# A change to a kernel

A Trainium2 kernel in raw Bass for eight cores. Each change is traced through the code before it is run; then its result is given, and at the end why.

## The inputs

From the reference program:

~~~python
kernel_name = 'mk_macaron_d1_jaxref_1024_7c04f3'
~~~

The reference program's inputs, by name, type and shape, before any split over the cores:

~~~text
L0_attn_x: float32 [16, 2048, 1024]
L0_attn_Wq: float32 [1024, 1024]
L0_attn_Wk: float32 [1024, 1024]
L0_attn_Wv: float32 [1024, 1024]
L0_attn_Wproj: float32 [1024, 1024]
L0_attn_lq1: float32 [64]
L0_attn_lk1: float32 [64]
L0_attn_lq2: float32 [64]
L0_attn_lk2: float32 [64]
L0_ffn_Wq: float32 [1024, 1024]
L0_ffn_bq: float32 [1024]
L0_ffn_Wk: float32 [1024, 1024]
L0_ffn_bk: float32 [1024]
L0_ffn_Wv: float32 [1024, 1024]
L0_ffn_bv: float32 [1024]
L0_ffn_Wr: float32 [1024, 16]
L0_ffn_br: float32 [16]
L0_ffn_Wo: float32 [256, 1024]
L0_ffn_bo: float32 [1024]
~~~

## The kernel

This version passes the check below. Parts that the changes do not touch are left out, as marked.

~~~python
import itertools
import math
import numpy as np
import ml_dtypes
import concourse.bass as bass
import concourse.mybir as mybir
from concourse.bass_utils import run_bass_kernel_spmd
F32 = mybir.dt.float32
BF16 = mybir.dt.bfloat16
U32 = mybir.dt.uint32
AF = mybir.ActivationFunctionType
ALU = mybir.AluOpType
AX = mybir.AxisListType
S = 2048
D = 1024
NT = 16
# ... lines 17 to 19 left out
NH = 8
FK = 4
FDH = 64
# ... lines 23 to 25 left out
LAMBDA_INIT = 0.8 - 0.6 * math.exp(-0.3 * 4)
# ... lines 27 to 49 left out
class Order:
    def __init__(self):
        self.count = {}
        self.at = None
    def on(self, sem):
        self.count[sem.name] = self.count.get(sem.name, 0) + 1
        self.at = (sem, self.count[sem.name])
        return sem, 1
class Mem:
    def __init__(self, nc):
# ... lines 60 to 76 left out
        sbuf = lambda n, s, d: nc.alloc_sbuf_tensor(n, list(s), d).ap()
# ... lines 78 to 88 left out
        self.wo = sbuf("wo", [128, 2048], BF16)
        self.pt = sbuf("pt", [128, 2048], BF16)
        self.zstrip = sbuf("zstrip", [128, NT * 256], BF16)
        self.zmom = sbuf("zmom", [128, 2 * NT * 6 + 64 + 32], F32)
        self.qkrstd = self.zmom[:, 256:288]
        self.stats = sbuf("stats", [128, 304], F32)
        self.rowbuf = sbuf("rowbuf", [128, 16], F32)
        self.cosb_bf = sbuf("cosb_bf", [128, NT * 32], BF16)
        self.sinb_bf = sbuf("sinb_bf", [128, NT * 32], BF16)
# ... lines 98 to 107 stand in the diff
        self.pwide = [ps[:, i * 1024:(i + 1) * 1024] for i in range(4)]
        self.psc = self.pwide[1:4]
        self.lneps_col = self.c32[:, 0:1]
        self.rmseps_col = self.c32[:, 1:2]
        self.neglam_col = self.c32[:, 2:3]
        self.lnomli_col = self.c32[:, 3:4]
        self.pcol = self.c32[:, 4:5]
        self.mr_col = self.c32[:, 5:6]
        self.ones16 = self.c32[:, 16:32]
        st = self.stats
        self.ln_mr, self.ln_lv, self.ln_r = (st[:, c0:c0 + 16] for c0 in (104, 120, 288))
        self.ln_bn = [st[:, 80:92], st[:, 92:104]]
        self.ln_mv = st[:, 32:64]
        mv = self.ln_mv.rearrange("p (t s) -> p t s", s=2)
        self.ln_mu, self.ln_var = mv[:, :, 0], mv[:, :, 1]
        vs = self.vstrips.bitcast(F32)
        self.acc = (self.scr2, vs[:, 0:1024])
        col = lambda a, n=1: self.sm[:, a:a + n]
# ... lines 126 to 143 stand in the diff
        self.qsel = self.qk_strm[:, 0:4096]
        self.ksel = self.qk_strm[:, 4096:8192]
        self.v_rows = (self.vprod, self.vprod2)
        self.ln_slots = (self.vprod2[:, 0:D], self.vprod[:, 0:D])
        self.ln_first_slots = [self.qk_strm[:, i * D:(i + 1) * D] for i in range(8)]
        scr12 = self.scr12.bitcast(BF16)
        self.p_ffn = ([scr12[:, i * 1024:(i + 1) * 1024] for i in range(4)] + [self.pt[:, 0:1024], self.pt[:, 1024:2048]],
# ... lines 151 to 156 stand in the diff
        self.z_turned = [self.qk_strm[:, 6144 + i * 1024:7168 + i * 1024] for i in range(2)]
        self.p_core = [scr12[:, i * 1024:(i + 1) * 1024] for i in range(4)] + [
            self.qk_strm[:, 4096 + i * 1024:5120 + i * 1024] for i in range(2)]
# ... lines 160 to 169 left out
        self.d_wr = a("d_wr")
# ... lines 171 to 182 left out
        self.dve = a("dve")
        self.act = a("act")
        self.pool = a("pool")
# ... lines 186 to 191 stand in the diff
            self.route[n] = a("r_" + n)
        self.wpair = a("wpair")
        self.fq, self.fq_ev, self.vinit, self.fv, self.fv_ev = a("fq"), a("fq_ev"), a("vinit"), a("fv"), a("fv_ev")
        self.fs, self.fe, self.fa, self.ff, self.fo, self.fr = a("fs"), a("fe"), a("fa"), a("ff"), a("fo"), a("fr")
        self.ap, self.ap_copy, self.ap_sq, self.ap_ms, self.ap_rs = a("ap"), a("ap_copy"), a("ap_sq"), a("ap_ms"), a("ap_rs")
        self.ap_norm, self.ap_cos, self.ap_sin, self.ap_rope = a("ap_norm"), a("ap_cos"), a("ap_sin"), a("ap_rope")
        self.wv = a("wv")
        self.av, self.av_ones, self.av_ev = a("av"), a("av_ones"), a("av_ev")
        self.cs, self.ce, self.cm, self.ca, self.cf = a("cs"), a("ce"), a("cm"), a("ca"), a("cf")
        self.c_rec, self.c_t1, self.c_bn, self.c_norm = a("c_rec"), a("c_t1"), a("c_bn"), a("c_norm")
        self.cz_var, self.cz_rs = a("cz_var"), a("cz_rs")
# ... lines 203 to 208 left out
    def ln2_turned(self, tt):
        if tt >= 9:
            return self.reg_a.rearrange("p (c t) -> p c t", c=NC)[:, :, tt * 128:(tt + 1) * 128]
        at = self.pt[:, (tt - 7) * 1024:(tt - 6) * 1024] if tt >= 7 else self.values(NT - 1 - tt)[:, 0:1024]
        return at.rearrange("p (c t) -> p c t", c=NC)
    def ln_input(self, L, i):
        tt = ln_tile(L, i)
        return self.x_early[tt - EARLY_FROM] if L == 3 and tt >= EARLY_FROM else self.x_tile(tt)
    def x_tile(self, tt):
        return self.x_res[:, tt * D:(tt + 1) * D]
GROUP = 4
FFN_BLOCKS = [(hp, qt, kt) for qt in range(NT) for hp in range(2) for kt in range(NT)]
# ... lines 221 to 233 stand in the diff
    if d == 0:
        return b + 1
# ... lines 236 to 243 stand in the diff
    return blocks[n * GROUP:(n + 1) * GROUP]
CORE_RING = [("scores", 0), ("scores", 1), ("scores", 2)]
for _n in range(0, CORE_GROUPS, 2):
    CORE_RING += [("scores", _m) for _m in (_n + 3, _n + 4) if _m < CORE_GROUPS]
    CORE_RING += [("out", quarter_before(_i)) for _m in (_n - 1, _n) for _i in tiles_from(_m)
                  if quarter_before(_i) is not None]
CORE_RING += [("out", quarter_before(_i)) for _i in tiles_from(CORE_GROUPS - 1) if quarter_before(_i) is not None]
LATE_QUARTERS = range(sum(kind == "out" for kind, _ in CORE_RING), QUARTERS)
# ... lines 252 to 265 left out
def rstd_count(L, tt):
    return sum(len(g) for g in LN_GROUPS[:L]) + sum(lo <= tt for lo, hi in LN_GROUPS[L])
# ... lines 268 to 277 left out
def ln_tile(L, i):
    if L % 3 == 2:
        return QT_ORDER[i]
    return NEXT_ORDER[i] if L == 3 else i
def pe_program(t, k):
    for b in range(NB):
        pe_router(t, k, 2 * b)
        pe_ffn(t, k, b, 0)
        pe_attn_qkv(t, k, b)
# ... lines 287 to 296 stand in the diff
            rstd = k.ln_r[:, tt:tt + 1].broadcast_to([128, 16])
            for half in range(2):
# ... lines 299 to 306 stand in the diff
        i.then_inc(k.s_mean, 1)
    t.wait_ge(k.s_mr, R + 1)
    t.matmul(small[0:16, 0:1], k.ones16, k.mr_col, start=True, stop=True).then_inc(k.s_mean, 1)
# ... lines 310 to 323 stand in the diff
        return k.ln2_turned(lo)[:, ch, :]
    if lo >= 9:
        return k.reg_a[:, ch * S + lo * 128:ch * S + hi * 128]
    return k.big_b.rearrange("p (t c) -> p t c", t=NT)[:, NT - hi:NT - lo, ch * 128:(ch + 1) * 128][:, ::-1, :]
def pe_ffn_qkv(t, k, f, L):
    second = f % 2
    for u, (w, hp, qb) in enumerate(itertools.product(range(2), range(2), range(4))):
        if qb == 0:
            t.wait_ge(k.wpair, 4 * f + 2 * w + hp + 1)
# ... lines 333 to 349 left out
        if u == 6:
# ... lines 351 to 354 left out
            i.then_inc(k.route["bias"], 1)
# ... lines 356 to 368 left out
    for tt in range(NT):
# ... lines 370 to 388 left out
def pe_ffn_out(t, k, f, i):
# ... lines 390 to 392 left out
    for half in range(2):
        cols = slice(half * 512, (half + 1) * 512)
# ... lines 395 to 398 left out
def pe_ffn_attn(t, k, f):
    n0 = FFN_GROUPS * f
    def scores(n):
# ... lines 402 to 404 left out
        for j, hi in itertools.product(range(GROUP), range(2)):
            hp, qt, kt = blocks[j]
# ... lines 407 to 414 left out
        for j, (hp, qt, kt) in enumerate(group_blocks(FFN_BLOCKS, n)):
# ... lines 416 to 446 left out
    f, L = 2 * b, 3 * b + 1
# ... lines 448 to 459 left out
        tt, w = u // 3, u % 3
# ... lines 461 to 478 left out
def core_released(t, k, b, at):
# ... lines 480 to 483 left out
    t.wait_ge(*((k.ce, CORE_GROUPS * b + n + 1) if kind == "scores" else (k.ar, QUARTERS * b + n + 1)))
def pe_attn_out(t, k, b, e):
    o, quarter = e // 4, e % 4
# ... lines 487 to 495 left out
def pe_attn_core(t, k, b):
    n0 = CORE_GROUPS * b
    def scores(n):
        pw = core_buffer(k, "scores", n)
        core_released(t, k, b, CORE_AT["scores", n])
        for j, (m, kt) in enumerate(group_blocks(CORE_BLOCKS, n)):
            d, p, side = CORE_TILES[m]
# ... lines 503 to 514 left out
    def attend(n):
        t.wait_ge(k.ce, n0 + n + 1)
        for j, (m, kt) in enumerate(group_blocks(CORE_BLOCKS, n)):
            d, p, side = CORE_TILES[m]
            last = kt == QT_PAIRS[d][side]
            if kt == 0:
# ... lines 521 to 523 left out
                if 128 * b + m >= 2:
                    t.wait_ge(k.cf, 128 * b + m - 1)
# ... lines 526 to 538 left out
    for n in range(0, CORE_GROUPS, 2):
# ... lines 540 to 542 left out
        for m in (n - 1, n):
            if m >= 0:
# ... lines 545 to 558 stand in the diff
        (k.rows[:, 192:256], w["lk2"][None, :].broadcast_to([128, 64])),
    ]:
# ... lines 561 to 563 left out
def act_program(s, k):
    c = Order()
    act_setup(s, k)
    for b in range(NB):
# ... lines 568 to 570 left out
                act_rstd(s, k, c, 0, (tt, tt + 1))
        act_router(s, k, c, 2 * b)
# ... lines 573 to 579 stand in the diff
        act_attn_core(s, k, c, b)
        act_router(s, k, c, 2 * b + 1)
# ... lines 582 to 584 left out
def act_rstd_log(s, k, c, L, group):
    lo, hi = group
    s.activation(out=k.ln_lv[:, lo:hi], in_=k.ln_var[:, lo:hi], func=AF.Ln, bias=k.lneps_col)._wait_ge(
        k.s_var, 16 * L + hi).then_inc(*c.on(k.s_log))
def act_rstd_exp(s, k, c, L, group):
    lo, hi = group
    s.activation(out=k.ln_r[:, lo:hi], in_=k.ln_lv[:, lo:hi], func=AF.Exp, scale=-0.5)._wait_ge(
        k.s_log, rstd_count(L, lo)).then_inc(*c.on(k.s_rstd))
# ... lines 593 to 595 left out
def act_router(s, k, c, R):
    r = k.route
    s.activation(out=k.r_junk, in_=k.r_row, func=AF.Exp, bias=k.r_nmx, accum_out=k.r_z)._wait_ge(
        r["nmx"], R + 1).then_inc(*c.on(k.act))
    s.activation(out=k.r_ec, in_=k.r_l, func=AF.Exp, bias=k.r_nmx).then_inc(*c.on(r["soft"]))
    s.activation(out=k.r_ge, in_=k.r_ds, func=AF.Exp)._wait_ge(r["ds"], R + 1).then_inc(*c.on(r["ge"]))
def act_ffn_weights(s, k, c, f):
    for w, hp in itertools.product(range(2), range(2)):
        c0 = (4 * w + 2 * hp) * 512
        s.copy(k.pair_weights(w, hp).rearrange("p (c s d) -> p s c d", c=NC, s=2),
               k.wsel[:, c0:c0 + 1024].rearrange("p (s c d) -> p s c d", s=2, c=NC))._wait_ge(
                   k.d_sel[2 * w + hp], 32 * (f + 1)).then_inc(*c.on(k.wpair))
def act_ffn_values(s, k, c, f):
    for tt in range(NT):
        s.copy(k.vstrips.rearrange("p (h t c) -> p h t c", h=FK, t=NT)[:, :, tt, 0:64],
               k.pb[tt % 4][:, 0:256].rearrange("p (h c) -> p h c", h=FK))._wait_ge(
                   k.fv, 16 * f + tt + 1).then_inc(*c.on(k.fv_ev))
def act_ffn_attn(s, k, c, f):
    b, ci = f // 2, f % 2
    L = 3 * b + 1 + 2 * ci
    groups = LN_GROUPS[L] if L < 3 * NB else []
    first = 8 * 1 + 4 if ci else 8 * 3 + 2
    log_at = {8 * (hi - 1) + first: (lo, hi) for lo, hi in groups if hi < NT and (ci or hi - lo == 2)}
    for n in range(FFN_GROUPS):
        s.activation(out=k.p_ffn[ci][n % 6], in_=ffn_buffer(k, "scores", n), func=AF.Exp, scale=0.125)._wait_ge(
# ... lines 621 to 628 left out
    for lo, hi in groups:
# ... lines 630 to 634 left out
def act_attn_qkv(s, k, c, b):
    sq = (k.scr, k.scr2)
    for tt in range(NT):
        for w in range(2):
# ... lines 639 to 645 left out
            s.activation(out=sq[w][:, 0:D], in_=pw, func=AF.Square).then_inc(*c.on(k.ap_sq))
# ... lines 647 to 655 left out
        s.copy(k.v_rows[tt % 2].rearrange("p (h c) -> p h c", h=NH)[:, :, 0:128],
               k.pwide[(3 * tt + 2) % 4].rearrange("p (h c) -> p h c", h=NH))._wait_ge(k.av, n + 1).then_inc(*c.on(k.av_ev))
    act_qk_rstd(s, k, c, 16 * b + NT - 1)
def act_qk_rstd(s, k, c, n):
    st = k.stats
    if n >= 1:
        s.wait_ge(k.ap_norm, 2 * n)
# ... lines 663 to 678 stand in the diff
        s.activation(out=k.p_core[n % 6], in_=core_buffer(k, "scores", n), func=AF.Exp, scale=0.125)._wait_ge(
# ... lines 680 to 691 stand in the diff
    c = Order()
    dve_setup(v, k, c)
# ... lines 694 to 705 left out
def dve_setup(v, k, c):
    for ap, val in [
        (k.ones_row_f32, 1.0), (k.ones16, 1.0), (k.lneps_col, LN_EPS), (k.rmseps_col, RMS_EPS),
        (k.lnomli_col, math.log(ONE_MINUS_LI)),
    ]:
# ... lines 711 to 722 stand in the diff
    n = 16 * L + tt
    bn = k.ln_bn[tt % 2]
    x = k.ln_input(L, tt)
# ... lines 726 to 729 left out
    v.bn_aggr(k.ln_mv[:, 2 * tt:2 * tt + 2], bn)._wait_ge(*c.at).then_inc(k.s_var, 1)
def dve_ln_apply(v, k, c, L, tt):
    n = 16 * L + tt
    one = slice(tt, tt + 1)
    if L == 0 and tt >= 8:
        v.wait_ge(*ln_landed(k, 0, tt - 8))
    if n >= 18:
        v.wait_ge(*(ln_landed(k, L, tt - 2) if tt >= 2 else ln_landed(k, L - 1, tt + 14)))
# ... lines 738 to 748 stand in the diff
    small = k.pb[5]
    wrT = k.r_wrT[R % 2]
    L = 3 * (R // 2) + 2 * (R % 2)
    v.wait_ge(k.s_rstd, rstd_count(L, NT - 1))
    if R == 0:
        v.wait_ge(k.d_setup, SETUP_LOADS * 16)
        v.reduce_sum(k.r_l1, wrT, axis=AX.X)._wait_ge(k.d_wr, 16).then_inc(*c.on(k.dve))
# ... lines 756 to 768 stand in the diff
    v.tensor_reduce(k.r_nmx, row, axis=AX.X, op=ALU.max, negate=True)._wait_ge(*c.at).then_inc(*c.on(r["nmx"]))
    v.scalar_tensor_tensor(k.r_junk2, row, k.r_l, k.r_one[:, 0:16], ALU.is_gt, ALU.mult,
                           accum_out=k.r_gt).then_inc(*c.on(k.dve))
    v.scalar_tensor_tensor(k.r_diag, row, k.r_l, k.r_lt, ALU.is_equal, ALU.mult, accum_out=k.r_eq).then_inc(*c.on(k.dve))
    v.tensor_add(k.r_rank, k.r_gt, k.r_eq)._wait_ge(*c.at).then_inc(*c.on(k.dve))
    v.tensor_scalar(k.r_hot, k.r_ranks, k.r_rank, None, ALU.is_equal)._wait_ge(*c.at).then_inc(*c.on(r["hot"]))
    v.tensor_scalar(k.r_sel, k.r_rank, float(FK), None, ALU.is_lt).then_inc(*c.on(k.dve))
    v.reciprocal(k.r_rz, k.r_z)._wait_ge(r["soft"], R + 1).then_inc(*c.on(k.dve))
# ... lines 777 to 793 stand in the diff
        if i == 0:
            v.wait_ge(k.route["bias"], f + 1)
        if f == 2 and i >= EARLY_FROM:
            v.wait_ge(k.d_x[i], 32)
        v.scalar_tensor_tensor(k.x_tile(i), k.pwide[3], 0.5, k.x_tile(i), ALU.mult, ALU.add).then_inc(*c.on(k.xb))
    v.memset(k.vstrips.rearrange("p (a c) -> p a c", c=65)[:, :, 64:65], 1.0).then_inc(*c.on(k.vinit))
    for u, (w, hp, qb) in enumerate(itertools.product(range(2), range(2), range(4))):
        v.tensor_scalar((k.qsel, k.ksel)[w][:, hp * S + qb * 512:hp * S + (qb + 1) * 512], k.pb[u % 4],
                        k.bias_col[:, 2 * w + hp:2 * w + hp + 1], k.gate_col[:, hp:hp + 1],
                        ALU.add, ALU.mult)._wait_ge(k.fq, 16 * f + u + 1).then_inc(*c.on(k.fq_ev))
        if u == 3:
            v.wait_ge(k.d_bo, 16 * (f + 1))
            v.tensor_tensor(k.bo_row[f % 2], k.pwide[3][0:1, :], k.bo_row[f % 2], ALU.add)._wait_ge(
# ... lines 807 to 813 left out
def dve_ffn_attn(v, k, c, f):
    b, ci = f // 2, f % 2
    def fixup(i):
# ... lines 817 to 820 left out
        v.tensor_mul(rd[:, 4:8], rd[:, 0:4], k.gate_row)._wait_ge(*c.at).then_inc(*c.on(k.dve))
        if z_uses(f, i) > 1:
            v.wait_ge(k.d_zf[i % 3], 16 * (z_uses(f, i) - 1))
        v.tensor_tensor(k.z_ring[i % 3].rearrange("p (a d) -> p a d", d=64), ob[:, :, 0:64],
                        rd[:, 4:8][:, :, None].broadcast_to([128, 4, 64]), ALU.mult)._wait_ge(
                            *c.at).then_inc(*c.on(k.ff))
    def add_output(i):
        x = k.x_tile(i)
        v.scalar_tensor_tensor(x, ffn_buffer(k, "out", i), 0.5, x, ALU.mult, ALU.add)._wait_ge(
            k.fo, 16 * f + i + 1).then_inc(*c.on(k.fr))
    def norm_after(i):
        L = 3 * b + 1
# ... lines 833 to 837 left out
        tt = NEXT_ORDER[j]
# ... lines 839 to 846 left out
    def centre_values(ch):
        strip = k.wv_strip.rearrange("p (h d) -> p h d", h=NH)
        v.reduce_sum(k.wv_mean, strip, axis=AX.X)._wait_ge(k.d_wv, 16 * (8 * b + ch + 1)).then_inc(*c.on(k.dve))
        v.tensor_scalar(k.wv_mean, k.wv_mean, -1.0 / 128, None, ALU.mult)._wait_ge(*c.at).then_inc(*c.on(k.dve))
        v.tensor_tensor(k.wselg[:, ch * D:(ch + 1) * D].rearrange("p (h d) -> p h d", h=NH), strip,
                        k.wv_mean[:, :, None].broadcast_to([128, NH, 128]), ALU.add)._wait_ge(*c.at).then_inc(*c.on(k.wv))
# ... lines 853 to 879 left out
def dve_attn_qkv(v, k, c, b):
    st = k.stats
# ... lines 882 to 886 left out
    for tt in range(NT):
        for w in range(2):
# ... lines 889 to 891 left out
            v.reduce_sum(st[:, 152 + 16 * w:168 + 16 * w], heads((k.scr, k.scr2)[w][:, 0:D]), axis=AX.X)._wait_ge(
# ... lines 893 to 895 left out
        if n:
            v.wait_ge(k.ap_rope, n)
        for w in range(2):
            v.tensor_tensor(heads(temps[w]), heads(qkv_f32(k, tt, w)),
                            k.qkrstd[:, 16 * w:16 * w + 16][:, :, None].broadcast_to([128, 16, 64]),
                            ALU.mult)._wait_ge(k.ap_copy, n + w + 1).then_inc(*c.on(k.ap_norm))
        if tt == 0:
# ... lines 903 to 906 left out
            for vr in k.v_rows:
                v.memset(vr.rearrange("p (h c) -> p h c", h=NH)[:, :, 128:129], 1.0).then_inc(*c.on(k.av_ones))
        cosb = k.cosb_bf[:, tt * 32:(tt + 1) * 32][:, None, None, :].broadcast_to(wide)
        sinb = k.sinb_bf[:, tt * 32:(tt + 1) * 32][:, None, None, :].broadcast_to(wide)
        for w in range(2):
            v.tensor_tensor(halves(temps[2 + w]), halves(temps[w]), cosb, ALU.mult)._wait_ge(
                k.ap_norm, n + w + 1).then_inc(*c.on(k.ap_cos))
            v.tensor_tensor(halves(temps[4 + w]), halves(temps[w])[:, :, ::-1, :], sinb, ALU.mult).then_inc(*c.on(k.ap_sin))
        for w in range(2):
# ... lines 916 to 920 left out
            v.tensor_tensor(out[:, :, 0, :], halves(temps[2 + w])[:, :, 0, :], halves(temps[4 + w])[:, :, 0, :],
                            ALU.add)._wait_ge(k.ap_sin, n + w + 1).then_inc(*c.on(k.dve))
            v.tensor_tensor(out[:, :, 1, :], halves(temps[2 + w])[:, :, 1, :], halves(temps[4 + w])[:, :, 1, :],
                            ALU.subtract).then_inc(*c.on(k.ap_rope))
def dve_attn_core(v, k, c, b):
    st, zm = k.stats, k.zmom
    L, R = 3 * b + 2, 2 * b + 1
    def z_head(i):
        d, p, side = CORE_TILES[i]
        return k.z_tiles[2 * (d % 2) + side][:, p * 128:(p + 1) * 128]
    def fixup(i):
        m = 128 * b + i
        d, p, side = CORE_TILES[i]
# ... lines 934 to 940 stand in the diff
            v.wait_ge(k.d_zT[side], 16 * (8 * b + d - 1))
        if i == 0:
            for slot in range(4):
                v.wait_ge(k.d_qk[slot], 128 * (b + 1))
        v.scalar_tensor_tensor(z_head(i), ob[:, 0:128], rd[:, 0:1], o2, ALU.mult, ALU.add)._wait_ge(
            k.c_t1, m + 1).then_inc(*c.on(k.cf))
    def statistics(i):
# ... lines 948 to 965 stand in the diff
    def add_quarter(e):
        x = k.x_tile(QT_ORDER[e // 4])[:, (e % 4) * 256:(e % 4 + 1) * 256]
        v.tensor_tensor(x, core_buffer(k, "out", e)[:, 0:256], x, ALU.add)._wait_ge(
            k.ao, QUARTERS * b + e + 1).then_inc(*c.on(k.ar))
    def norm_stats(o):
        v.wait_ge(k.ar, QUARTERS * b + 4 * o + 4)
        dve_ln_stats(v, k, c, L, o)
    def norm(o):
        if o == 0:
# ... lines 975 to 987 stand in the diff
            norm_stats(2 * (d - 2) + 1)
        if p == 4 and d >= 1:
            normalise(d - 1, 1)
        if p in (5, 6) and d >= 2:
# ... lines 992 to 1017 stand in the diff
    for tt in range(NT):
        g.dma_start(out=k.x_tile(tt), in_=xv[0, tt]).then_inc(k.d_x[tt], 16)
# ... lines 1020 to 1030 left out
def pool_exchange(g, k, b):
    yv = k.y_io.rearrange("(b t p) f -> b t p f", b=NB, p=128)
    xv = k.x_io.rearrange("(b t p) f -> b t p f", b=NB, p=128)
    for tt in range(NT):
        g.dma_start(out=yv[b, tt], in_=k.x_tile(tt))._wait_ge(
            k.fr, 16 * (2 * b + 1) + tt + 1).then_inc(k.d_y[tt], 16)
        if b + 1 < NB and tt < EARLY_FROM:
            g.wait_ge(k.d_y[tt], 16 * (b + 1))
            g.dma_start(out=k.x_tile(tt), in_=xv[b + 1, tt]).then_inc(k.d_x[tt], 16)
# ... lines 1040 to 1042 left out
    for tt in range(EARLY_FROM, NT):
        g.dma_start(out=k.x_early[tt - EARLY_FROM], in_=xv[b + 1, tt]).then_inc(k.d_early[tt - EARLY_FROM], 16)
def pool_late(g, k, b):
    xv = k.x_io.rearrange("(b t p) f -> b t p f", b=NB, p=128)
    for tt in range(EARLY_FROM, NT):
        g.wait_ge(k.d_y[tt], 16 * b)
        g.dma_start(out=k.x_tile(tt), in_=xv[b, tt]).then_inc(k.d_x[tt], 16)
# ... lines 1050 to 1052 left out
def pool_ffn(g, k, b, ci):
    f = 2 * b + ci
    w = k.wts
    slot = [k.big_b[:, i * NC * D:(i + 1) * NC * D] for i in range(2)]
# ... lines 1057 to 1062 stand in the diff
        load_wo()
    g.wait_ge(k.route["rows"], f + 1)
    for i, name in enumerate(("ffn_wq", "ffn_wk", "ffn_wv")):
        if f == 2 and i == 2:
            load_wo()
        for h in range(FK):
            g.indirect_dma_start(out=k.wsel[:, (4 * i + h) * 512:(4 * i + h + 1) * 512], out_offset=None, in_=w[name][:, :],
                                 in_offset=bass.IndirectOffsetOnAxis(ap=k.sel_rows[:, h:h + 1], axis=0)).then_inc(
# ... lines 1071 to 1073 left out
    if ci == 0:
        strips = [(c, name) for c in range(NC) for name in ("attn_wqT", "attn_wkT", "attn_wvT")]
        g.wait_ge(k.fv, 16 * (f + 1))
        for i, (ch, name) in enumerate(strips):
# ... lines 1078 to 1080 left out
            if i % 3 < 2:
                g.dma_start(out=slot[i % 3][:, ch * D:(ch + 1) * D], in_=src).then_inc(k.d_aw[i % 3], 16)
            else:
# ... lines 1084 to 1089 stand in the diff
        for j in range(2):
            g.wait_ge(k.d_v[j], 16 * (8 * b + (hi + 1 - j) // 2))
        g.dma_start(out=k.big_b.rearrange("p (t c) -> p t c", c=V_COLS)[:, lo:hi, 0:NH * 129], in_=vt[:, lo:hi, :]).then_inc(
# ... lines 1093 to 1098 left out
    for n in range(CORE_GROUPS):
# ... lines 1100 to 1103 left out
        for j, (i, kt) in enumerate(group_blocks(CORE_BLOCKS, n)):
            d, p, side = CORE_TILES[i]
            if kt == QT_PAIRS[d][side]:
# ... lines 1107 to 1112 stand in the diff
    for b in range(NB):
        sp_ffn_first(q, k, b)
        sp_attn(q, k, b)
# ... lines 1116 to 1119 left out
    for tt in range(NT):
        q.wait_ge(k.d_y[tt], 16 * NB)
def load_router_weights(q, k, second):
    q.dma_start(out=k.r_wrT[second], in_=k.wts["ffn_wrT"][:, :]).then_inc(k.d_wr, 16)
# ... lines 1124 to 1143 left out
    for tt in range(NT - 3, NT):
# ... lines 1145 to 1152 left out
        for tt in range(NT - 3, NT):
            turn_normed(q, k, 3 * b + 3, tt)
def sp_attn(q, k, b):
# ... lines 1156 to 1160 left out
    def turn_z(d, side):
        if d:
            q.wait_ge(k.ao, QUARTERS * b + 4 * (2 * d - 2 + side) + 4)
        elif b:
            q.wait_ge(k.ao, QUARTERS * b)
        q.dma_start_transpose(k.z_turned[side].rearrange("p (c t) -> p c t", c=NC),
                              k.z_tiles[2 * (d % 2) + side])._wait_ge(
                                  k.c_norm, 2 * (8 * b + d) + side + 1).then_inc(k.d_zT[side], 16)
    for tt in range(NT):
# ... lines 1170 to 1256 left out
~~~

## The check

Each version is built for the chip and then run in the instruction-level simulator with its race detector on. The run must end, and the outputs must be finite and agree with the reference within bounds. A version can fail by a data race, a semaphore race, a deadlock, NaN or inf, wrong values, a read of memory that it has not written, or a refusal by the build. The simulator fills memory that was never written with NaN and refuses most reads of bytes that still belong to an earlier tile. The race detector takes semaphore waits and drains, with what follows from them, as order. Queue order serves between TensorE's matmuls and transposes, except in the row-tile case below; on another engine it does not order a compute instruction's write after an earlier compute instruction's read, whatever the distance. It also counts as data races, when nothing orders them, two engines on one PSUM bank and 32-partition quadrant, reads included; two matmuls from different row tiles of one tiling mode into one bank and quadrant; and two Pool instructions in which different Q7 cores both read or both write the same 16 partitions, the cores being counted from each operand's start partition. A wait on an engine's compute instruction covers its earlier compute instructions. Most reads of SBUF or PSUM bytes last written under another tensor's name are refused, padding included.

## Change 1, to the kernel above

~~~diff
--- before.py
+++ after.py
@@ -98,10 +98,10 @@
         self.tri_bf = sbuf("tri_bf", [128, 128], BF16)
         self.c32 = sbuf("c32", [128, 32], F32)
         self.ones_row_f32 = sbuf("ones_row_f32", [1, 128], F32)
-        self.sm = sbuf("sm", [16, 576], F32)
+        self.sm = sbuf("sm", [16, 832], F32)
         self.sel_rows = sbuf("sel_rows", [128, 4], U32)
         self.gbv = sbuf("gbv", [128, 2], BF16)
-        self.rows = sbuf("rows", [128, 392], F32)
+        self.rows = sbuf("rows", [128, 264], F32)
         self.zst = sbuf("zst", [128, 268], F32)
         ps = nc.alloc_psum_tensor("ps", [128, 4096], F32).ap()
         self.pb = [ps[:, i * 512:(i + 1) * 512] for i in range(8)]
@@ -126,18 +126,18 @@
         self.r_lt, self.r_id, self.r_ranks, self.r_one, self.r_h128 = (
             col(0, 16), col(16, 16), col(32, 4), col(36, 128), col(164, 128))
         self.r_br = col(292)
-        self.r_bias = [col(296 + 64 * i, 64) for i in range(3)]
+        self.r_bias = [col(296, 128), col(576, 128), col(704, 128)]
         (self.r_l1, self.r_l2, self.r_l, self.r_nmx, self.r_gt, self.r_eq, self.r_rank, self.r_sel, self.r_z, self.r_rz,
          self.r_ec, self.r_ds, self.r_ge, self.r_rg, self.r_gate, self.r_nws) = (col(488 + i) for i in range(16))
         self.r_hot, self.r_hotg = col(504, 4), col(508, 4)
         self.r_junk, self.r_junk2, self.r_diag, self.r_row = (col(512 + 16 * i, 16) for i in range(4))
+        self.r_l1b, self.r_l12 = col(293), col(294)
         zf = self.zstrip.bitcast(F32)
         self.r_wrT = (self.scr[0:16, :], vs[0:16, 1024:2048])
         self.r_prod = zf[0:16, 0:1024]
-        self.r_hotb = zf[0:16, 1024:1792]
-        self.r_hotgb = zf[0:16, 1792:2048]
         self.bo_row = (self.reg_a.bitcast(F32)[0:1, 4096:5120], self.big_b.bitcast(F32)[0:1, 0:1024])
-        self.gate_col, self.gate_row, self.bias_col = self.rowbuf[:, 0:2], self.rowbuf[:, 2:6], self.rowbuf[:, 6:12]
+        self.cols8, self.gate_row = self.rowbuf[:, 0:8], self.rowbuf[:, 8:12]
+        self.gate_col, self.bias_col = self.cols8[:, 0:2], self.cols8[:, 2:8]
         self.wsel = self.wselg[:, 0:6144]
         self.z_ring = [self.zstrip[:, i * 256:(i + 1) * 256] for i in range(3)]
         self.zt_ring = [self.zstrip[:, 768 + i * 256:1024 + i * 256] for i in range(3)]
@@ -151,6 +151,7 @@
                       [self.reg_a[:, i * 1024:(i + 1) * 1024] for i in range(6)])
         self.q_turned = [self.qk_strm[:, i * 1024:(i + 1) * 1024] for i in range(4)] + [
             self.wo[:, i * 1024:(i + 1) * 1024] for i in range(2)]
+        self.mean_tmp = [self.wo.bitcast(F32)[:, i * 256:(i + 1) * 256] for i in range(2)]
         self.z_tiles = [self.zstrip[:, i * 1024:(i + 1) * 1024] for i in range(4)]
         self.wv_strip = zf[:, 1024:2048]
         self.wv_mean = self.zst[:, 260:268]
@@ -186,6 +187,7 @@
         self.lneps, self.lam_dot, self.lam_exp = a("lneps"), a("lam_dot"), a("lam_exp")
         self.xb, self.s_var, self.s_log, self.s_rstd = a("xb"), a("s_var"), a("s_log"), a("s_rstd")
         self.s_out, self.s_acc, self.s_mr, self.s_mean = a("s_out"), a("s_acc"), a("s_mr"), a("s_mean")
+        self.s_beside, self.s_half = a("s_beside"), a("s_half")
         self.route = {}
         for n in ("diag", "row", "nmx", "soft", "hot", "idx", "rows", "ds", "ge", "sum", "hotg", "hotb", "cols", "gb",
                   "gbv", "crow", "crow_ev", "bias"):
@@ -221,13 +223,19 @@
 FFN_GROUPS = len(FFN_BLOCKS) // GROUP
 QT_PAIRS = [(7, 8)] + [(15 - i, i) for i in range(7)]
 QT_ORDER = [qt for two in QT_PAIRS for qt in two]
-CORE_TILES = [(d, p, side) for d in range(NH) for p in range(NH) for side in range(2)]
+CORE_TILES = [(d, p, side) for d in range(NH - 1) for p in range(NH) for side in range(2)] + [
+    (NH - 1, p, side) for side in range(2) for p in range(NH)]
 CORE_BLOCKS = [(i, kt) for i, (d, p, side) in enumerate(CORE_TILES) for kt in range(QT_PAIRS[d][side] + 1)]
 CORE_GROUPS = len(CORE_BLOCKS) // GROUP
 PAIR_GROUPS = CORE_GROUPS // NH
 VALUE_LOADS = [(0, 0), (0, 3), (0, 7), (1, 12)]
 QUARTERS = 4 * NT
 OUT_LAG = 12
+LAST = 16 * (NH - 1)
+LAST_QUARTERS = dict(zip((0, 2, 4, 5, 6, 7, 8, 9, 10, 11, 12, 13), range(8 * (NH - 1) - OUT_LAG, QUARTERS - 8)))
+MEANS_BESIDE = 12
+LAST_PIECES = {s: [j] for j, s in enumerate((1, 3, 5, 7, 8, 11, 12, 13, 14), 8 * (NH - 3) - 5)}
+LAST_PIECES[15] = list(range(8 * (NH - 3) + 4, 4 * MEANS_BESIDE))
 def q_slot(d, side):
     return 2 * (d % 2) + side if d else 4 + side
 def q_uses(b, d):
@@ -236,8 +244,18 @@
     return 4 * b + d // 2 + 1 if d % 2 else 3 * b + d // 2
 def quarter_before(i):
     d, p, side = CORE_TILES[i]
+    if d == NH - 1:
+        return LAST_QUARTERS.get(i - LAST)
     e = NH * d + p - OUT_LAG
     return e if side == 0 and e >= 0 else None
+def moments_count(b, d, side):
+    return (NH + 1) * b + d + 1 + (d == NH - 1 and side == 1)
+def mean_pieces(i):
+    d, p, side = CORE_TILES[i]
+    if d == NH - 1:
+        return LAST_PIECES.get(i - LAST, [])
+    j = 8 * (d - 2) + p - 5
+    return [j] if side and j >= 0 else []
 def tiles_from(n):
     return [i for i, kt in group_blocks(CORE_BLOCKS, n) if kt == 0] if n >= 0 else []
 def group_blocks(blocks, n):
@@ -287,10 +305,20 @@
         pe_attn_core(t, k, b)
         pe_router(t, k, 2 * b + 1)
         pe_ffn(t, k, b, 1)
+def pe_means(t, k, R, lo, hi):
+    L = 3 * (R // 2) + 2
+    for o in range(lo, hi):
+        t.wait_ge(k.s_rstd, rstd_count(L, o))
+        rstd = k.ln_r[:, o:o + 1].broadcast_to([128, 16])
+        for half in range(2):
+            i = t.matmul(k.pb[half][0:16, 0:512], rstd, k.x_tile(QT_ORDER[o])[:, half * 512:(half + 1) * 512],
+                         start=False, stop=(o == NT - 1))
+            if o == NT - 1:
+                i.then_inc((k.s_half, k.s_mean)[half], 1)
 def pe_router(t, k, R):
     r = k.route
     small = k.pb[5]
-    one16, one128, one1 = k.r_one[:, 0:16], k.r_one, k.r_one[:, 0:1]
+    one16, one128 = k.r_one[:, 0:16], k.r_one
     if R == 0:
         for tt in range(NT):
             t.wait_ge(k.s_rstd, tt + 1)
@@ -299,8 +327,8 @@
                 i = t.matmul(k.pb[6 + half][0:16, 0:512], rstd, k.x_tile(tt)[:, half * 512:(half + 1) * 512],
                              start=(tt == 0), stop=(tt == NT - 1))
         i.then_inc(k.s_mean, 1)
-    else:
-        t.wait_ge(k.s_acc, 16 * R)
+    elif R % 2 == 0:
+        t.wait_ge(k.s_acc, 16)
         for half in range(2):
             i = t.matmul(k.pb[6 + half][0:16, 0:512], k.ones16, k.acc[R % 2][:, half * 512:(half + 1) * 512],
                          start=True, stop=True)
@@ -310,14 +338,9 @@
     t.matmul(small[0:16, 16:32], one16, k.r_diag, start=True, stop=True)._wait_ge(r["diag"], R + 1).then_inc(r["row"], 1)
     t.matmul(k.pb[4][:, 0:4], k.r_h128, k.r_hot, start=True, stop=True)._wait_ge(r["hot"], R + 1).then_inc(r["idx"], 1)
     t.matmul(small[0:16, 32:33], one16, k.r_ge, start=True, stop=True)._wait_ge(r["ge"], R + 1).then_inc(r["sum"], 1)
-    t.wait_ge(r["hotg"], R + 1)
-    for hp in range(2):
-        t.matmul(small[:, 72 + hp:73 + hp], k.r_hotgb[:, 128 * hp:128 * hp + 128], one1, start=True, stop=True)
-    t.matmul(small[:, 74:78], one128, k.r_hotg, start=True, stop=True)
-    t.wait_ge(r["hotb"], R + 1)
-    for i in range(6):
-        m = t.matmul(small[:, 78 + i:79 + i], k.r_hotb[:, 128 * i:128 * i + 128], one1, start=True, stop=True)
-    m.then_inc(r["cols"], 1)
+    for i in range(3):
+        t.matmul(small[:, 80 + 4 * i:84 + 4 * i], k.r_bias[i], k.r_hot, start=True, stop=True)
+    t.matmul(small[:, 76:80], one128, k.r_hotg, start=True, stop=True)._wait_ge(r["hotg"], R + 1).then_inc(r["cols"], 1)
 LN2_RUNS = [[(0, 4)], [(4, 7), (7, 8)], [(8, 9), (9, 12)], [(12, 16)]]
 def ln2_run(k, ch, lo, hi):
     if hi - lo == 1:
@@ -545,14 +568,24 @@
                 attend(m)
     attend(CORE_GROUPS - 1)
     for e in LATE_QUARTERS:
+        if e == QUARTERS - 4:
+            t.wait_ge(k.cf, 128 * (b + 1))
+            t.wait_ge(k.s_beside, 4 * MEANS_BESIDE * (b + 1))
+            for half in range(2):
+                t.matmul(k.pb[half][0:16, 0:512], k.ones16, k.acc[1][:, half * 512:(half + 1) * 512],
+                         start=True, stop=False)
+            pe_means(t, k, 2 * b + 1, MEANS_BESIDE, NT - 2)
         pe_attn_out(t, k, b, e)
+    pe_means(t, k, 2 * b + 1, NT - 2, NT)
 SETUP_LOADS = 11
 def act_setup(s, k):
     w, cst = k.wts, k.cst
     for dst, src in [
         (k.tri_bf, cst["tri_bf"][:, :]), (k.sm[:, 0:292], cst["router"][:, :]), (k.pcol, cst["pcol"][:, :]),
-        (k.r_br, w["ffn_br"][:, :]), (k.r_bias[0], w["ffn_bq"][:, :]), (k.r_bias[1], w["ffn_bk"][:, :]),
-        (k.r_bias[2], w["ffn_bv"][:, :]),
+        (k.r_br, w["ffn_br"][:, :]),
+        (k.r_bias[0].rearrange("p (a d) -> p a d", a=2), w["ffn_bq"][:, None, :].broadcast_to([16, 2, FDH])),
+        (k.r_bias[1].rearrange("p (a d) -> p a d", a=2), w["ffn_bk"][:, None, :].broadcast_to([16, 2, FDH])),
+        (k.r_bias[2].rearrange("p (a d) -> p a d", a=2), w["ffn_bv"][:, None, :].broadcast_to([16, 2, FDH])),
         (k.rows[:, 0:64], w["lq1"][None, :].broadcast_to([128, 64])),
         (k.rows[:, 64:128], w["lk1"][None, :].broadcast_to([128, 64])),
         (k.rows[:, 128:192], w["lq2"][None, :].broadcast_to([128, 64])),
@@ -573,7 +606,7 @@
         act_ffn_weights(s, k, c, 2 * b)
         act_ffn_values(s, k, c, 2 * b)
         if b == 0:
-            s.activation(out=k.rows[:, 386:388], in_=k.rows[:, 384:386], func=AF.Exp)._wait_ge(
+            s.activation(out=k.rows[:, 258:260], in_=k.rows[:, 256:258], func=AF.Exp)._wait_ge(
                 k.lam_dot, 1).then_inc(*c.on(k.lam_exp))
         act_ffn_attn(s, k, c, 2 * b)
         act_attn_qkv(s, k, c, b)
@@ -663,16 +696,19 @@
     s.activation(out=st[:, 256:288], in_=st[:, 152:184], func=AF.Ln, bias=k.rmseps_col, scale=1.0 / HD)._wait_ge(
         k.ap_ms, 2 * n + 2).then_inc(*c.on(k.act))
     s.activation(out=k.qkrstd, in_=st[:, 256:288], func=AF.Exp, scale=-0.5)._wait_ge(*c.at).then_inc(*c.on(k.ap_rs))
+def moments_of(a, d, side):
+    return a.rearrange("p (h s) -> p h s", s=2)[:, :, side] if d == NH - 1 else a
 def act_attn_core(s, k, c, b):
     st = k.stats
     L = 3 * b + 2
-    def rstd(d):
+    def rstd(d, side):
+        cols = lambda a: moments_of(a, d, side)
         if 8 * b + d:
             s.wait_ge(k.c_norm, 2 * (8 * b + d))
-        s.activation(out=st[:, 136:152], in_=k.zmom[:, 208:224], func=AF.Ln, bias=k.lneps_col, scale=1.0 / 128)._wait_ge(
-            k.cz_var, 8 * b + d + 1).then_inc(*c.on(k.act))
-        s.activation(out=st[:, 224:240], in_=st[:, 136:152], func=AF.Exp, scale=-0.5, bias=k.lnomli_col)._wait_ge(
-            *c.at).then_inc(*c.on(k.cz_rs))
+        s.activation(out=cols(st[:, 136:152]), in_=cols(k.zmom[:, 208:224]), func=AF.Ln, bias=k.lneps_col,
+                     scale=1.0 / 128)._wait_ge(k.cz_var, moments_count(b, d, side)).then_inc(*c.on(k.act))
+        s.activation(out=cols(st[:, 224:240]), in_=cols(st[:, 136:152]), func=AF.Exp, scale=-0.5,
+                     bias=k.lnomli_col)._wait_ge(*c.at).then_inc(*c.on(k.cz_rs))
     for n in range(CORE_GROUPS):
         if n == 4:
             s.wait_ge(k.ap_norm, 32 * (b + 1))
@@ -680,12 +716,15 @@
             k.cs, CORE_GROUPS * b + n + 1).then_inc(*c.on(k.ce))
         d, at = n // PAIR_GROUPS, n % PAIR_GROUPS
         if d >= 1 and at == 7:
-            rstd(d - 1)
-        if d >= 2 and at == 19:
+            rstd(d - 1, 0)
+        log_at = 23 if d == NH - 1 else 19
+        if d >= 2 and at == log_at:
             act_rstd_log(s, k, c, L, (2 * d - 4, 2 * d - 2))
-        if d >= 2 and at == 21:
+        if d >= 2 and at == log_at + 2:
             act_rstd_exp(s, k, c, L, (2 * d - 4, 2 * d - 2))
-    rstd(NH - 1)
+        if d == NH - 1 and at == 28:
+            rstd(d, 0)
+    rstd(NH - 1, 1)
     for group in LN_GROUPS[L][6:]:
         act_rstd(s, k, c, L, group)
 def dve_program(v, k):
@@ -711,12 +750,12 @@
         v.memset(ap, val).then_inc(*c.on(k.lneps))
 def dve_lambda(v, k, c):
     R = k.rows
-    v.tensor_mul(R[:, 256:320], R[:, 0:64], R[:, 64:128]).then_inc(*c.on(k.dve))
-    v.tensor_mul(R[:, 320:384], R[:, 128:192], R[:, 192:256]).then_inc(*c.on(k.dve))
-    v.reduce_sum(R[:, 384:385], R[:, 256:320], axis=AX.X)._wait_ge(*c.at).then_inc(*c.on(k.dve))
-    v.reduce_sum(R[:, 385:386], R[:, 320:384], axis=AX.X)._wait_ge(*c.at).then_inc(*c.on(k.lam_dot))
-    v.tensor_sub(R[:, 388:389], R[:, 386:387], R[:, 387:388])._wait_ge(k.lam_exp, 1).then_inc(*c.on(k.dve))
-    v.tensor_scalar(k.neglam_col, R[:, 388:389], LAMBDA_INIT, -1.0, ALU.add, ALU.mult)._wait_ge(
+    v.tensor_mul(R[:, 0:64], R[:, 0:64], R[:, 64:128]).then_inc(*c.on(k.dve))
+    v.tensor_mul(R[:, 128:192], R[:, 128:192], R[:, 192:256]).then_inc(*c.on(k.dve))
+    v.reduce_sum(R[:, 256:257], R[:, 0:64], axis=AX.X)._wait_ge(*c.at).then_inc(*c.on(k.dve))
+    v.reduce_sum(R[:, 257:258], R[:, 128:192], axis=AX.X)._wait_ge(*c.at).then_inc(*c.on(k.lam_dot))
+    v.tensor_sub(R[:, 260:261], R[:, 258:259], R[:, 259:260])._wait_ge(k.lam_exp, 1).then_inc(*c.on(k.dve))
+    v.tensor_scalar(k.neglam_col, R[:, 260:261], LAMBDA_INIT, -1.0, ALU.add, ALU.mult)._wait_ge(
         *c.at).then_inc(*c.on(k.dve))
     v.wait_ge(*c.at)
 def dve_ln_stats(v, k, c, L, tt):
@@ -738,11 +777,11 @@
     v.tensor_scalar(ln_slot(k, L, tt), k.ln_input(L, tt), k.ln_mu[:, one], k.ln_r[:, one],
                     ALU.subtract, ALU.mult)._wait_ge(k.s_rstd, rstd_count(L, tt)).then_inc(*c.on(k.s_out))
 def dve_mean(v, k, c, R, tt):
-    x, r, acc = k.ln_input(3 * (R // 2) + 2 * (R % 2), tt), k.ln_r[:, tt:tt + 1], k.acc[R % 2]
+    x, r, acc = k.ln_input(3 * (R // 2), tt), k.ln_r[:, tt:tt + 1], k.acc[R % 2]
     if tt == 0:
         v.tensor_scalar(acc, x, r, None, ALU.mult).then_inc(k.s_acc, 1)
     else:
-        v.wait_ge(k.s_acc, 16 * (R - 1) + tt)
+        v.wait_ge(k.s_acc, tt)
         v.scalar_tensor_tensor(acc, x, r, acc, ALU.mult, ALU.add).then_inc(k.s_acc, 1)
 def dve_router(v, k, c, R):
     r = k.route
@@ -756,13 +795,23 @@
         v.tensor_scalar(k.r_nws, k.r_l1, -1.0 / S, None, ALU.mult)._wait_ge(*c.at).then_inc(*c.on(k.dve))
     v.scalar_tensor_tensor(k.ln_mr, k.ln_r, 1.0, k.ln_mu, ALU.mult, ALU.mult, accum_out=k.mr_col).then_inc(*c.on(k.s_mr))
     v.wait_ge(k.d_wr, 16 * (R + 1))
-    v.wait_ge(k.s_mean, 2 * R + 2)
     if R:
         v.wait_ge(r["gb"], R)
-    v.scalar_tensor_tensor(k.r_prod, k.pwide[3][0:16, :], 1.0 / S, wrT, ALU.mult, ALU.mult,
+    mean = k.pwide[0 if R % 2 else 3]
+    if R % 2:
+        v.wait_ge(k.s_half, R // 2 + 1)
+    else:
+        v.wait_ge(k.s_mean, 2 * R + 1)
+    v.scalar_tensor_tensor(k.r_prod[:, 0:512], mean[0:16, 0:512], 1.0 / S, wrT[:, 0:512], ALU.mult, ALU.mult,
                            accum_out=k.r_l1).then_inc(*c.on(k.dve))
+    v.wait_ge(k.s_mean, 2 * R + 1)
+    v.scalar_tensor_tensor(k.r_prod[:, 512:1024], mean[0:16, 512:1024], 1.0 / S, wrT[:, 512:1024], ALU.mult, ALU.mult,
+                           accum_out=k.r_l1b).then_inc(*c.on(k.dve))
+    prods = c.at
+    v.wait_ge(k.s_mean, 2 * R + 2)
     v.scalar_tensor_tensor(k.r_l2, k.pb[5][0:16, 0:1], k.r_nws, k.r_br, ALU.mult, ALU.add).then_inc(*c.on(k.dve))
-    v.tensor_add(k.r_l, k.r_l1, k.r_l2)._wait_ge(*c.at).then_inc(*c.on(k.dve))
+    v.tensor_add(k.r_l12, k.r_l1, k.r_l1b)._wait_ge(*prods).then_inc(*c.on(k.dve))
+    v.tensor_add(k.r_l, k.r_l12, k.r_l2)._wait_ge(*c.at).then_inc(*c.on(k.dve))
     v.tensor_scalar(k.r_diag, k.r_id, k.r_l, None, ALU.mult)._wait_ge(*c.at).then_inc(*c.on(r["diag"]))
     row = k.r_row
     v.tensor_copy(row, small[0:16, 16:32])._wait_ge(r["row"], R + 1).then_inc(*c.on(k.dve))
@@ -777,17 +826,16 @@
     v.wait_ge(*c.at)
     v.scalar_tensor_tensor(k.r_ds, k.r_ec, k.r_rz, k.r_sel, ALU.mult, ALU.mult).then_inc(*c.on(r["ds"]))
     v.tensor_scalar(k.sel_rows, k.pb[4][:, 0:4], k.pcol, None, ALU.add)._wait_ge(r["idx"], R + 1).then_inc(*c.on(r["rows"]))
-    for i in range(3):
-        v.tensor_tensor(k.r_hotb[:, 256 * i:256 * i + 256].rearrange("p (a d) -> p a d", d=64),
-                        k.r_hot[:, :, None].broadcast_to([16, 4, 64]), k.r_bias[i][:, None, :].broadcast_to([16, 4, 64]),
-                        ALU.mult).then_inc(*c.on(r["hotb"] if i == 2 else k.dve))
     v.reciprocal(k.r_rg, small[0:16, 32:33])._wait_ge(r["sum"], R + 1).then_inc(*c.on(k.dve))
     v.tensor_mul(k.r_gate, k.r_ge, k.r_rg)._wait_ge(*c.at).then_inc(*c.on(k.dve))
     v.wait_ge(*c.at)
-    v.tensor_scalar(k.r_hotg, k.r_hot, k.r_gate, None, ALU.mult).then_inc(*c.on(k.dve))
-    v.tensor_scalar(k.r_hotgb.rearrange("p (a d) -> p a d", d=64), k.r_hot[:, :, None].broadcast_to([16, 4, 64]),
-                    k.r_gate, None, ALU.mult).then_inc(*c.on(r["hotg"]))
-    v.tensor_copy(k.rowbuf[:, 0:12], small[:, 72:84])._wait_ge(r["cols"], R + 1).then_inc(*c.on(r["gb"]))
+    v.tensor_scalar(k.r_hotg, k.r_hot, k.r_gate, None, ALU.mult).then_inc(*c.on(r["hotg"]))
+    v.wait_ge(r["cols"], R + 1)
+    v.tensor_copy(k.gate_row, small[:, 76:80]).then_inc(*c.on(k.dve))
+    for s in range(2):
+        part = slice(64 * s, 64 * s + 64)
+        picked = small[part, 76:92].rearrange("p (a h s) -> p a h s", h=2, s=2)[:, :, :, s]
+        v.tensor_copy(k.cols8[part].rearrange("p (a h) -> p a h", h=2), picked).then_inc(*c.on(r["gb"] if s else k.dve))
     v.tensor_mul(k.gbv, k.bias_col[:, 4:6], k.gate_col)._wait_ge(*c.at).then_inc(*c.on(r["gbv"]))
 def dve_ffn_qkv(v, k, c, f):
     def add_bias(i):
@@ -934,7 +982,7 @@
         ob, rd, o2 = k.pb[i % 2], k.zst[:, 2 * (i % 2):2 * (i % 2) + 2], k.zst[:, 4 + 128 * (i % 2):132 + 128 * (i % 2)]
         v.reciprocal(rd, ob[:, 0:258].rearrange("p (a c) -> p a c", c=129)[:, :, 128:129])._wait_ge(
             k.ca, m + 1).then_inc(*c.on(k.c_rec))
-        if i and not (p == 0 and side == 0):
+        if i and i % 16:
             statistics(i - 1)
         v.tensor_scalar(o2, ob[:, 129:257], rd[:, 1:2], k.neglam_col, ALU.mult, ALU.mult)._wait_ge(k.c_rec, m + 1).then_inc(*c.on(k.c_t1))
         if p == 0 and 8 * b + d >= 2:
@@ -948,18 +996,21 @@
         d, p, side = CORE_TILES[i]
         m0 = 96 * (d % 2) + 6 * (2 * p + side)
         v.bn_stats(zm[:, m0:m0 + 6], z_head(i))._wait_ge(k.cf, 128 * b + i + 1).then_inc(*c.on(k.c_bn))
-    def moments(d):
+    def moments(d, side):
         mm = zm[:, 96 * (d % 2):96 * (d % 2) + 96].rearrange("p (t s) -> p t s", s=6)
-        var, dif, sq = (zm[:, 192 + 16 * i:208 + 16 * i] for i in range(1, 4))
-        v.wait_ge(k.c_bn, 128 * b + 16 * d + 16)
-        if 8 * b + d:
-            v.wait_ge(k.cz_rs, 8 * b + d)
+        var, dif, sq = (moments_of(zm[:, 192 + 16 * i:208 + 16 * i], d, side) for i in range(1, 4))
+        if d == NH - 1:
+            mm = mm.rearrange("p (h e) s -> p h e s", e=2)[:, :, side]
+            var, dif, sq = (a[:, :, None] for a in (var, dif, sq))
+        v.wait_ge(k.c_bn, 128 * b + 16 * d + (8 if d == NH - 1 and side == 0 else 16))
+        if moments_count(b, d, side) > 1:
+            v.wait_ge(k.cz_rs, moments_count(b, d, side) - 1)
         v.tensor_tensor(dif, mm[:, :, 1:2], mm[:, :, 4:5], ALU.subtract).then_inc(*c.on(k.dve))
         v.tensor_tensor(var, mm[:, :, 2:3], mm[:, :, 5:6], ALU.add).then_inc(*c.on(k.dve))
         v.tensor_tensor(sq, dif, dif, ALU.mult)._wait_ge(*c.at).then_inc(*c.on(k.dve))
         v.scalar_tensor_tensor(var, sq, 32.0, var, ALU.mult, ALU.add)._wait_ge(*c.at).then_inc(*c.on(k.cz_var))
     def normalise(d, side):
-        v.wait_ge(k.cz_rs, 8 * b + d + 1)
+        v.wait_ge(k.cz_rs, moments_count(b, d, side))
         z = k.z_tiles[2 * (d % 2) + side].rearrange("p (h d) -> p h d", h=NH)
         rs = st[:, 224:240].rearrange("p (h s) -> p h s", s=2)[:, :, side]
         v.tensor_tensor(z, z, rs[:, :, None].broadcast_to([128, NH, 128]), ALU.mult).then_inc(*c.on(k.c_norm))
@@ -975,13 +1026,12 @@
             for i in range(2):
                 v.wait_ge(k.d_v[i], 128 * (b + 1))
         dve_ln_apply(v, k, c, L, o)
-        dve_mean(v, k, c, R, o)
     def between(d, p):
         if quarter_before(16 * d + 2 * p) is not None:
             add_quarter(quarter_before(16 * d + 2 * p))
         if p == 0 and d >= 1:
             statistics(16 * d - 1)
-            moments(d - 1)
+            moments(d - 1, 0)
         if p == 2 and d >= 1:
             normalise(d - 1, 0)
         if p == 3 and d >= 2:
@@ -992,26 +1042,44 @@
             norm(2 * (d - 2) + p - 5)
         if p == 7 and d >= 1:
             norm_stats(2 * (d - 1))
+    def between_last(step):
+        d = NH - 1
+        if quarter_before(LAST + step) is not None:
+            add_quarter(quarter_before(LAST + step))
+        if step == 0:
+            statistics(LAST - 1)
+            moments(d - 1, 0)
+        if step in (3, 4):
+            normalise(d - 1, step - 3)
+        if step in (6, 10, 14):
+            norm_stats((11, 12, 13)[(step - 6) // 4])
+        if step in (11, 12):
+            norm(step - 1)
+        if step == 9:
+            moments(d, 0)
+        if step == 13:
+            normalise(d, 0)
     for i, (d, p, side) in enumerate(CORE_TILES):
-        if side == 0:
+        if d == NH - 1:
+            between_last(i - LAST)
+        elif side == 0:
             between(d, p)
         fixup(i)
     statistics(len(CORE_TILES) - 1)
-    moments(NH - 1)
-    o = QUARTERS // 4 - 3
-    for e in range(4 * o, 4 * o + 4):
+    moments(NH - 1, 1)
+    for e in range(QUARTERS - 8, QUARTERS - 6):
         add_quarter(e)
-    norm_stats(o)
-    normalise(NH - 1, 0)
     normalise(NH - 1, 1)
-    for i in (o - 1, o):
-        norm(i)
-    for i in (o + 1, o + 2):
-        for e in range(4 * i, 4 * i + 4):
-            add_quarter(e)
-        norm_stats(i)
-    for i in (o + 1, o + 2):
-        norm(i)
+    for e in range(QUARTERS - 6, QUARTERS - 4):
+        add_quarter(e)
+    norm_stats(14)
+    norm(12)
+    norm(13)
+    for e in range(QUARTERS - 4, QUARTERS):
+        add_quarter(e)
+    norm_stats(15)
+    norm(14)
+    norm(15)
 def pool_program(g, k):
     c = Order()
     xv = k.x_io.rearrange("(b t p) f -> b t p f", b=NB, p=128)
@@ -1057,6 +1125,8 @@
     def load_wo():
         if f:
             g.wait_ge(k.fo, 16 * f)
+        if ci:
+            g.wait_ge(k.s_beside, 4 * MEANS_BESIDE * (b + 1))
         g.dma_start(out=k.wo.rearrange("p (c f) -> p c f", f=D),
                     in_=w["ffn_wo"].rearrange("(c p) f -> p c f", p=128)).then_inc(k.d_wo, 16)
     if f != 2:
@@ -1084,6 +1154,21 @@
                 if ch:
                     g.wait_ge(k.wv, 8 * b + ch)
                 g.dma_start(out=k.wv_strip, in_=src).then_inc(k.d_wv, 16)
+def pool_mean(g, k, c, b, j):
+    o, quarter = j // 4, j % 4
+    n = 4 * MEANS_BESIDE * b + j
+    cols = slice(quarter * 256, (quarter + 1) * 256)
+    x, r, acc = k.x_tile(QT_ORDER[o])[:, cols], k.ln_r[:, o:o + 1], k.acc[1][:, cols]
+    g.wait_ge(k.s_rstd, rstd_count(3 * b + 2, o))
+    if o == 0:
+        if quarter == 0:
+            g.wait_ge(k.ap_rope, 32 * (b + 1))
+        g.tensor_scalar(acc, x, r, None, ALU.mult).then_inc(k.s_beside, 1)
+    else:
+        tmp = k.mean_tmp[j % 2]
+        g.wait_ge(k.s_beside, n - 1)
+        g.tensor_scalar(tmp, x, r, None, ALU.mult).then_inc(*c.on(k.pool))
+        g.tensor_tensor(acc, acc, tmp, ALU.add)._wait_ge(*c.at).then_inc(k.s_beside, 1)
 def pool_attn(g, k, c, b):
     vt = k.vhat_d.rearrange("(t p) c -> p t c", p=128)
     def load_values(i, lo, hi):
@@ -1107,6 +1192,8 @@
                 pt = k.p_core[n % 6].rearrange("p (a q) -> p a q", a=2)[:, :, j * 128:(j + 1) * 128]
                 g.tensor_tensor(pt, pt, k.tri_bf[:, None, :].broadcast_to([128, 2, 128]), ALU.mult)._wait_ge(
                     k.ce, CORE_GROUPS * b + n + 1).then_inc(*c.on(k.cm))
+                for piece in mean_pieces(i):
+                    pool_mean(g, k, c, b, piece)
 def sp_program(q, k):
     for tt in range(NT):
         turn_normed(q, k, 0, tt)
~~~

### Trace

1. Hunks in order.
- Mem: `sm` grows to 832 columns, `rows` shrinks to 264, `r_bias` becomes three 128-wide blocks, `r_l1b` and `r_l12` take columns 293 and 294. `r_hotb` and `r_hotgb` go, `cols8` and `gate_row` split `rowbuf`, and `mean_tmp` lies in `wo`. Semaphores `s_beside` and `s_half` are added.
- Tables: pair 7 runs side 0, then side 1. `LAST_QUARTERS`, `LAST_PIECES`, `moments_count` and `mean_pieces` are added.
- PE: `pe_means` accumulates in banks 0 and 1. `pe_router` takes the `s_acc` path only for even R, and three bias matmuls into `small` (bank 5) come before the `hotg` wait.
- ACT: the bias loads are doubled, `rstd(d, side)` replaces `rstd(d)`, and the log and exp trips move for d = 7.
- DVE: lambda scratch is in place, the router product is split in halves with a reordered `s_mean` wait, the hotb products are removed, and moments, normalise and the tail are reordered.
- Pool: `load_wo` gains an `s_beside` wait, and `pool_mean` is added.

2. New addresses. `sm` columns 576:704 and 704:832 end at 832, and 296:424 stops before 488. Columns 293 and 294 are free beside `r_br` at 292. `r_l1b` is written as an accumulator before `r_l12` reads it. Lambda uses `rows` up to 260 of 264. The growth is 1024 bytes less 512, so no space sum is needed.

3. Does the pair 7 order stay consistent? Side 0 tiles have 10 blocks and side 1 tiles 7, so 80 + 56 = 136 blocks = 34 groups. Quarters for d < 7 reach 8*6+7-12 = 43, and `LAST_QUARTERS` maps steps 0,2,4,...,13 to 44..55. That makes 56 outs in the ring, with 56..63 late. `norm_stats(11)` at step 6 needs quarter 47, added at step 5; `norm_stats(12)` at step 10 needs 51, added at step 9; `norm_stats(13)` at step 14 needs 55, added at step 13. The counts agree.

4. Moments. `moments(7, 0)` at step 9 needs `c_bn` 112+8 = 120. `fixup` of tile 120 runs `statistics(119)` at step 8, so 120 is reached. `moments_count` gives 8 and 9 for d = 7 at b = 0, and 10 for b = 1, d = 0. `rstd(7, 0)` follows group 28 while `normalise(7, 0)` opens step 13, at block 115 in group 28. PE issues scores ahead of attends, so no cycle forms there.

5. `pool_mean`. Pieces 0..34 come from d = 2..6, 35..43 from the nine steps, 44..47 from step 15. Piece 0 ends tile (2,5,1), block 101 in group 25, after the ACT exp at 21. Piece 40 needs group (10,12), whose exp follows trip 25, and step 11 ends in group 26. For `tmp`, `g.wait_ge(k.s_beside, n - 1)` covers piece j-2, the previous reader of that half. `wo` served d = 0 queries, which PE finished before the `ce` counts Pool has passed by d = 2. `load_wo` then waits for 48*(b+1). This part holds.

6. `pe_means` in banks 0 and 1. At e = 60 PE waits `cf` 128*(b+1), so the last fixup has read `pb[0]` and `pb[1]`. The opening matmuls have start=True over 512 columns, the later ones start=False. Out quarters use banks 2 to 7, so no other group clears those bits. `s_half` rises once per odd R, and `s_mean` still twice per R, matching `2 * R + 1` and `2 * R + 2`.

7. Moved wait in `dve_router`. At R = 0, `reduce_sum(k.r_l1, ...)` is followed by `v.tensor_scalar(k.r_nws, k.r_l1, -1.0 / S, ...)`, which reads `r_l1`. The first product then writes `accum_out=k.r_l1`. What orders this write after that read? Formerly `s_mean` at 2 stood between. Its second increment comes from the PE matmul behind `t.wait_ge(k.s_mr, R + 1)`, and the `s_mr` producer is a DVE instruction issued after `r_nws`. Now only `s_mean` at 1 precedes the write. That increment ends the 32 matmuls waiting only on `s_rstd`, which does not depend on `r_nws`. `d_wr` is a load count, and `r["gb"]` is skipped for R = 0. By the check's rule, queue order on DVE does not order a write after an earlier read. This pair is unordered.

8. Bias matmuls in `pe_router`. After `t.matmul(small[0:16, 32:33], one16, k.r_ge, ...)` incremented `sum`, the old code waited for `hotg`. That wait stood ahead of every further write to `small`. The new code goes straight to `t.matmul(small[:, 80 + 4 * i:84 + 4 * i], k.r_bias[i], k.r_hot, ...)` for i = 0, 1, 2, with no wait. Only the fourth, `small[:, 76:80]`, waits on `hotg`.

9. Who reads bank 5 then? DVE runs `v.reciprocal(k.r_rg, small[0:16, 32:33])._wait_ge(r["sum"], R + 1)`. That read is in partitions 0 to 15, quadrant 0. The bias matmuls write all 128 partitions of the same bank, quadrant 0 included. The `sum` increment releases the read, and the same point in PE's queue releases the writes. `hotg`, which would prove the read finished, is awaited only by the later matmul. The Trainium skill's PSUM page states that two engines on one bank and quadrant collide even at disjoint columns. Columns 32 and 80..91 being apart therefore does not help.

10. Could some other edge order them? The three matmuls come after the PE waits on `hot` and `ge`, both of which are incremented before the reciprocal. None follows it. The conflict is thus present for every R, and is certain by dependence rather than by a lucky schedule.

11. Remaining places. `picked` takes `small[part, 76:92]`, 16 columns split as 4 by 2 by 2, and `cols8` takes 8 values per half, gates first and then biases. `r_bias` holds the 64 values twice, so both partition halves carry each head's bias. DVE reads these after `cols`, which covers all four matmuls. The values come out right.

12. Weighing. Tables, semaphore totals and deadlock order hold. Two unordered pairs remain: the `r_l1` rewrite in router 0, and soon after it the bank 5 conflict between the bias matmuls and the reciprocal. Both are data races in the first router, and the second stands even if the first went unreported. A failure by data race is expected.

Verdict before the run: it fails with a data race (chance of passing: 4 in 100).

### Result

The version failed with a data race.

~~~text
RaceCondition: Single-core race (core 0)
WRITE(sm) without proper synchronization with prior op READ(sm) which is DVE instruction #71, but this WRITE is only synchronized with DVE instructions through #70.
Prior Instruction I-26248 : DVE TensorScalarPtr wait:S[dve]>=33 out=[dt.float32@sm_set+503:[[832, 16], [1, 1]]] in=[dt.float32@sm_set+488:[[832, 16], [1, 1]], -0.00048828125] op0=AluOpType.mult reverse0=False op1=AluOpType.bypass reverse1=False apply_transpose=False is_tensor_scalar_addr=False is_scalar_tensor_tensor=False is_tensor_tensor_scan=False negate_second_output=False  update:S[dve]++1
Current Instruction I-26252 : DVE TensorScalarPtr out=[dt.float32@zstrip_set:[[2048, 16], [1, 512]], dt.float32@sm_set+488:[[832, 16], [1, 1]]] in=[dt.float32@ps_set+3072:[[4096, 16], [1, 512]], 0.00048828125, dt.float32@scr12_set:[[2048, 16], [1, 512]]] op0=AluOpType.mult reverse0=False op1=AluOpType.mult reverse1=False apply_transpose=False is_tensor_scalar_addr=False is_scalar_tensor_tensor=True is_tensor_tensor_scan=False negate_second_output=False  update:S[dve]++1
~~~

## Trying a fix

Step 7 of the trace found this fault. DVE instruction #71 reads sm+488 (`r_l1`) into sm+503 (`r_nws`); the first product rewrites sm+488, synchronized only through #70. The product needs a DVE wait. Steps 8 to 10 found the second race, on bank 5: the bias matmuls must precede `sum`.

~~~diff
--- before.py
+++ after.py
@@ -338,7 +338,7 @@
     t.matmul(small[0:16, 16:32], one16, k.r_diag, start=True, stop=True)._wait_ge(r["diag"], R + 1).then_inc(r["row"], 1)
     t.matmul(k.pb[4][:, 0:4], k.r_h128, k.r_hot, start=True, stop=True)._wait_ge(r["hot"], R + 1).then_inc(r["idx"], 1)
-    t.matmul(small[0:16, 32:33], one16, k.r_ge, start=True, stop=True)._wait_ge(r["ge"], R + 1).then_inc(r["sum"], 1)
     for i in range(3):
         t.matmul(small[:, 80 + 4 * i:84 + 4 * i], k.r_bias[i], k.r_hot, start=True, stop=True)
+    t.matmul(small[0:16, 32:33], one16, k.r_ge, start=True, stop=True)._wait_ge(r["ge"], R + 1).then_inc(r["sum"], 1)
     t.matmul(small[:, 76:80], one128, k.r_hotg, start=True, stop=True)._wait_ge(r["hotg"], R + 1).then_inc(r["cols"], 1)
 LN2_RUNS = [[(0, 4)], [(4, 7), (7, 8)], [(8, 9), (9, 12)], [(12, 16)]]
@@ -804,5 +804,5 @@
         v.wait_ge(k.s_mean, 2 * R + 1)
     v.scalar_tensor_tensor(k.r_prod[:, 0:512], mean[0:16, 0:512], 1.0 / S, wrT[:, 0:512], ALU.mult, ALU.mult,
-                           accum_out=k.r_l1).then_inc(*c.on(k.dve))
+                           accum_out=k.r_l1)._wait_ge(*c.at).then_inc(*c.on(k.dve))
     v.wait_ge(k.s_mean, 2 * R + 1)
     v.scalar_tensor_tensor(k.r_prod[:, 512:1024], mean[0:16, 512:1024], 1.0 / S, wrT[:, 512:1024], ALU.mult, ALU.mult,
~~~

At the first product `c.at` is `s_mr` at R + 1, raised after #71, so the wait covers that read. The bias matmuls now follow the `hot` wait, which covers the row copy out of bank 5, and `sum` covers them before the reciprocal. No count changes and no wait points backwards, so a deadlock is unlikely. The risk left is a fault in the Pool means or the pair 7 order that the early stop hid. Chance of passing: 83 in 100.

The patched version passed the check.

The pass confirms that the two patches together leave no reported race or deadlock; it was not run on a chip. By the printed code each patch orders its pair. The bank 5 move had no report and no run alone, so it is not proven. "The bias matmuls must precede `sum`" is too strong: placing them behind the `hotg` wait would also do. The product's wait is needed for `r_l1` only at R = 0, yet it holds at every R, which gives up the product's freedom from `s_mr` in later routers.

## Why change 1 failed

The deciding rule is the check's: off TensorE, queue order does not order a compute instruction's write after an earlier compute instruction's read. Before the change, the `s_mean` wait at `2 * R + 2` protected the read, through the `s_mr` chain.

On a chip this pair is probably harmless: the Trainium skill calls VectorE strict FIFO, and the write ends a 512-element stream issued later. Its measured stale case is read-after-write.

The trace in hindsight. Step 7 decided it and names exactly the pair in the message, including the lost ordering through `s_mr`. In step 2 "so no space sum is needed" does not follow from a net growth of 512 bytes per partition; that the memory fits is shown by the passing build of the patched version, whose allocations are the same. The counts in steps 3 to 5 hold on recount: 136 blocks, 34 groups, quarters 44..55, pieces 0..47.

Step 6's "Out quarters use banks 2 to 7" rests partly on the body of `core_buffer`, which is left out; only `psc` is printed.

The second fault, that of steps 8 to 10, was not run to a report, since the patched version mends it in the same try. By the PSUM page it would be a real hardware error whenever the two accesses overlap in time. The pass also shows that the simulator meets no deadlock in the order that steps 3 to 5 examine.

To carry over. When a semaphore wait is moved later past an instruction that reuses a scratch column, check which earlier reads on the same engine it covered through another engine's chain, the first trip's setup reads included. When a wait before a matmul is dropped, check reads of that bank released by the preceding matmul.
